# A change to a kernel

A Trainium2 kernel in raw Bass. Each change is traced through the code before it is run; then its result is given, and at the end why.

## The inputs

From the reference program:

~~~python
kernel_name = 'mk_conv_seq_d1_conv_nchw256_r2_398f8d'
_drawn_inputs = setup_inputs
def setup_inputs(seed: int=0):
    np.random.seed(seed)
    _w = jnp.asarray
    def _rec_inputs():
        import jax
        import jax.numpy as jnp
        _gk = jax.random.key(seed)
        x = -0.0002928 + 1 * jax.random.normal(jax.random.fold_in(_gk, 1), (4, 128, 32, 32), jnp.float32)
        return x
    x = _rec_inputs()
    def _L0_conv_setup():
        import jax, jax.numpy as jnp
        import numpy as np
        EPS = 1e-05
        N_GROUPS = 4
        key = jax.random.key(seed)
        ks = jax.random.split(key, 4)
        B, C, H, W = (4, 128, 32, 32)
        x = jax.random.normal(ks[0], (B, C, H, W), dtype=jnp.float32)
        gn_gamma = jnp.ones((C,), dtype=jnp.float32)
        gn_beta = jnp.zeros((C,), dtype=jnp.float32)
        w_qkv = jax.random.normal(ks[1], (3 * C, C), dtype=jnp.float32) / np.sqrt(C)
        b_qkv = jnp.zeros((3 * C,), dtype=jnp.float32)
        w_out = jax.random.normal(ks[2], (C, C), dtype=jnp.float32) / np.sqrt(C)
        b_out = jnp.zeros((C,), dtype=jnp.float32)
        return {'x': x, 'gn_gamma': gn_gamma, 'gn_beta': gn_beta, 'w_qkv': w_qkv, 'b_qkv': b_qkv, 'w_out': w_out, 'b_out': b_out}
    _L0_conv_all = _L0_conv_setup()
    _L0_conv_in = {k: v for k, v in _L0_conv_all.items() if k in ('gn_gamma', 'gn_beta', 'w_qkv', 'b_qkv', 'w_out', 'b_out')}
    del _L0_conv_all
    return {'x': x, 'L0_conv_gn_gamma': _L0_conv_in['gn_gamma'], 'L0_conv_gn_beta': _L0_conv_in['gn_beta'], 'L0_conv_w_qkv': _L0_conv_in['w_qkv'], 'L0_conv_b_qkv': _L0_conv_in['b_qkv'], 'L0_conv_w_out': _L0_conv_in['w_out'], 'L0_conv_b_out': _L0_conv_in['b_out']}
def setup_inputs(seed=0):
    import zlib
    import numpy as np
    out = dict(_drawn_inputs(seed))
    spreads = {'L0_conv_gn_gamma': (1.0, 0.2),
     'L0_conv_gn_beta': (0.0, 0.1),
     'L0_conv_b_qkv': (0.0, 0.1),
     'L0_conv_b_out': (0.0, 0.1)}
    factors = {}
    for name, (base, spread) in spreads.items():
        noise = np.random.default_rng([zlib.crc32(name.encode()), seed]).standard_normal(out[name].shape)
        drawn = base * np.exp(spread * noise) if base else spread * noise
        out[name] = jnp.asarray(drawn.astype(out[name].dtype))
    for name, factor in factors.items():
        out[name] = (out[name] * factor).astype(out[name].dtype)
    return out
~~~

## The kernel

This version passes the check below.

~~~python
import concourse.bass as bass
from concourse import mybir
from contextlib import ExitStack
def attention_kernel(nc, x, gamma, beta, w_qkv, b_qkv, w_out, b_out, out):
    fp32 = mybir.dt.float32
    fp32r = mybir.dt.float32r
    ALU = mybir.AluOpType
    ACT = mybir.ActivationFunctionType
    AX = mybir.AxisListType
    BATCHES, C, H, W = x.shape
    N = H * W
    GROUPS = 4
    CG = C // GROUPS
    EPS = 1e-5
    SCALE = float(C) ** -0.5
    HALF = 512
    HALVES = N // HALF
    BLOCKS = N // 128
    QB = HALF // 128
    KB = HALF // 128
    PAIR = BLOCKS // QB
    PJ = 6
    K0, K1, Q0, Q1, VA, VB = range(PJ)
    RING = 4
    x_v = x.rearrange("b c h w -> b c (h w)")
    out_v = out.rearrange("b c h w -> b c (h w)")
    ctx = ExitStack()
    with ctx:
        def sb(name, shape, dt=fp32):
            return ctx.enter_context(nc.sbuf_tensor(name, shape, dt))
        def ps(name, shape):
            return ctx.enter_context(nc.psum_tensor(name, shape, fp32))
        def sem(name):
            return ctx.enter_context(nc.semaphore(name))
        xs = sb("xs", [C, BATCHES * N])
        wqkv = sb("wqkv", [128, 3, C])
        wout = sb("wout", [128, C])
        vec_rows = sb("vec_rows", [6, C])
        vecs = sb("vecs", [C, 6])
        GAMMA, BETA, BQ, BK, BV, BOUT = (vecs[:, i:i + 1] for i in range(6))
        ident = sb("ident", [128, 128])
        group_mean = sb("group_mean", [128, 128])
        minus_half = sb("minus_half", [128, BATCHES])
        wq_hi, wq_lo = sb("wq_hi", [C, C], fp32r), sb("wq_lo", [C, C], fp32r)
        wk_hi, wk_lo = sb("wk_hi", [C, C], fp32r), sb("wk_lo", [C, C], fp32r)
        wout_t = sb("wout_t", [C, C])
        wv_out = sb("wv_out", [C, C])
        bq_scaled = sb("bq_scaled", [C, 1])
        out_bias = sb("out_bias", [C, 1])
        stats = sb("stats", [C, BATCHES * HALVES, 6])
        mean_var = sb("mean_var", [C, BATCHES, 2])
        dev = sb("dev", [C, BATCHES])
        spread = sb("spread", [C, BATCHES])
        var_eps = sb("var_eps", [C, BATCHES])
        rstd = sb("rstd", [C, BATCHES])
        norm_a = sb("norm_a", [C, BATCHES])
        shift = sb("shift", [C, BATCHES])
        norm_b = sb("norm_b", [C, BATCHES])
        y = sb("y", [C, N])
        y_hi, y_lo = sb("y_hi", [C, N], fp32r), sb("y_lo", [C, N], fp32r)
        y_keys = sb("y_keys", [C, N])
        q_hi, q_lo = sb("q_hi", [C, N], fp32r), sb("q_lo", [C, N], fp32r)
        k_hi, k_lo = sb("k_hi", [C, 2 * N], fp32r), sb("k_lo", [C, 2 * N], fp32r)
        v_hi, v_lo = sb("v_hi", [128, N], fp32r), sb("v_lo", [128, N], fp32r)
        neg_max = sb("neg_max", [128, BLOCKS])
        row_sum = sb("row_sum", [128, BLOCKS])
        inv_sum = sb("inv_sum", [128, BLOCKS])
        probs = sb("probs", [128, RING, N])
        pt_hi = sb("pt_hi", [128, 2, BLOCKS, HALF], fp32r)
        pt_lo = sb("pt_lo", [128, 2, BLOCKS, HALF], fp32r)
        result = sb("result", [C, 2, HALF])
        scores = ps("scores", [128, 2, N])
        turned = ps("turned", [128, 2, HALF])
        mixed = ps("mixed", [C, HALF])
        projected = ps("projected", [128, HALF])
        FIRST_BANK = (projected, mixed, turned[:, 0, :], turned[:, 1, :])
        s_x = [sem(f"x_loaded{b}") for b in range(BATCHES)]
        s_x_half = sem("second_half_of_first_x_loaded")
        s_w = sem("weights_loaded")
        s_vecs = sem("vectors_loaded")
        s_vecs_turned = sem("vectors_turned")
        s_vecs_ready = sem("vectors_ready")
        s_const = sem("constants_made")
        s_step = sem("dve_step")
        s_means = sem("channel_means_ready")
        s_gmean = sem("group_means_ready")
        s_spread = sem("channel_spreads_ready")
        s_gvar = sem("group_variances_ready")
        s_var_eps = sem("variance_eps_ready")
        s_rstd = sem("rstd_ready")
        s_norm = sem("norm_ready")
        s_wt = sem("weights_turned")
        s_wt_hi = sem("weight_heads_ready")
        s_wt_done = sem("weights_evacuated")
        s_y = sem("y_ready")
        s_y_first = sem("half_of_first_y_ready")
        s_y_hi_first = sem("half_of_first_y_head_ready")
        s_y_lo_first = sem("half_of_first_y_tail_ready")
        s_y_hi = sem("y_head_ready")
        s_y_lo = sem("y_tail_ready")
        s_y_keys = sem("y_keys_ready")
        s_pj = sem("projected_ready")
        s_pj_hi = sem("projection_head_ready")
        s_pj_lo = sem("projection_tail_ready")
        s_scores = sem("scores_ready")
        s_max = sem("max_ready")
        s_exp = sem("exp_ready")
        s_inv = sem("inv_sum_ready")
        s_probs = sem("probs_normalised")
        s_turned = sem("probs_turned")
        s_pt_hi = sem("turned_head_ready")
        s_pt_lo = sem("turned_tail_ready")
        s_mixed = sem("mixed_chunk_done")
        s_result = sem("result_ready")
        s_stored = [sem("stored_even"), sem("stored_odd")]
        s_pool = sem("pool_go")
        block_ctx = ctx.enter_context(nc.Block())
        def wait(eng, s, value):
            if isinstance(value, int) and value <= 0:
                return
            eng.wait_ge(s, value)
        @block_ctx.sync
        def _(sp):
            sp.dma_start(xs[:, 0:HALF], x_v[0, :, 0:HALF]).then_inc(s_x[0], 16)
            sp.dma_start(wqkv[:, :, :], w_qkv.rearrange("(t p) c -> p t c", p=128)).then_inc(s_w, 16)
            sp.dma_start(wout[:, :], w_out).then_inc(s_w, 16)
            for b in range(1, BATCHES):
                sp.dma_start(xs[:, b * N:(b + 1) * N], x_v[b]).then_inc(s_x[b], 16)
            def store(b, g):
                sp.wait_ge(s_result, PAIR_GROUPS * b + g + 1)
                sp.dma_start(out_v[b, :, g * HALF:(g + 1) * HALF] if isinstance(b, int) else
                             out_v[bass.ds(b, 1), :, g * HALF:(g + 1) * HALF].rearrange("b c n -> (b c) n"),
                             result[:, g, :]).then_inc(s_stored[g], 16)
            with sp.Fori(0, BATCHES) as b:
                for g in range(PAIR_GROUPS):
                    store(b, g)
            for g in range(PAIR_GROUPS):
                sp.wait_ge(s_stored[g], 16 * BATCHES)
        @block_ctx.gpsimd
        def _(pool):
            pool.memset(ident[:, :], 0.0).then_inc(s_const, 1)
            pool.memset(group_mean[:, :], 0.0).then_inc(s_const, 1)
            pool.memset(minus_half[:, :], -0.5).then_inc(s_const, 1)
            pool.wait_ge(s_const, 3)
            pool.affine_select(out=ident[:, :], in_=ident[:, :], compare_op=ALU.not_equal, fill=1.0,
                               base=0, pattern=[[-1, 128]], channel_multiplier=1).then_inc(s_const, 1)
            for g in range(GROUPS):
                pool.wait_ge(s_const, 4 + g)
                pool.memset(group_mean[g * CG:(g + 1) * CG, g * CG:(g + 1) * CG], 1.0 / CG).then_inc(s_const, 1)
            def rstd_of(lo, hi, n):
                pool.wait_ge(s_var_eps, n)
                pool.tensor_tensor(rstd[:, lo:hi], var_eps[:, lo:hi], minus_half[:, lo:hi],
                                   ALU.pow).then_inc(s_rstd, 1)
            def y_tail(c):
                pool.wait_ge(s_y_hi, c)
                pool.tensor_tensor(y_lo[:, :], y[:, :], y_hi[:, :].bitcast(fp32),
                                   ALU.subtract).then_inc(s_y_lo, 1)
            def normalise(b, i):
                pool.wait_ge(s_inv, BLOCKS * b + i + 1)
                pool.sem_inc(s_pool, 1)
                pool.tensor_scalar(probs[:, i % RING, :], probs[:, i % RING, :], inv_sum[:, i:i + 1], 1.0,
                                   ALU.mult, ALU.mult).then_inc(s_probs, 1)
            rstd_of(0, 1, 1)
            normalise(0, 0)
            normalise(0, 1)
            def steps(b, lo, hi, last=False, first=False):
                for i in range(lo, hi):
                    if i == 3:
                        y_tail(b + 1)
                    if i + 2 < BLOCKS:
                        normalise(b, i + 2)
                    elif not last:
                        normalise(b + 1, i + 2 - BLOCKS)
                    if first and i == 0:
                        rstd_of(1, BATCHES, 2)
            steps(0, 0, QB, first=True)
            with pool.Fori(0, BATCHES - 1) as b:
                steps(b, QB, BLOCKS)
                steps(b + 1, 0, QB)
            steps(BATCHES - 1, QB, BLOCKS, last=True)
        @block_ctx.scalar
        def _(act):
            act.dma_start(xs[:, HALF:N], x_v[0, :, HALF:N]).then_inc(s_x_half, 16)
            row = 0
            for v in (gamma, beta, b_qkv, b_out):
                rows = v.shape[0] // C
                act.dma_start(vec_rows[row:row + rows, :],
                              v.rearrange("(t c) -> t c", c=C)).then_inc(s_vecs, 16)
                row += rows
            def y_head(c):
                act.wait_ge(s_y, c)
                act.wait_ge(s_pj, PJ * c - PJ + Q1 + 1)
                act.activation(y_hi[:, :], y[:, :], ACT.Copy).then_inc(s_y_hi, 1)
            def keep_y(c):
                wait(act, s_y, c)
                if not isinstance(c, int) or c >= 1:
                    act.wait_ge(s_pj, PJ * c)
                act.activation(y_keys[:, :], y[:, :], ACT.Copy).then_inc(s_y_keys, 1)
            def projection_head(c, p, bank=projected):
                act.wait_ge(s_pj, PJ * c + p + 1)
                bank = bank[:, 0:HALF]
                if p in (K0, K1):
                    half = bass.ds(c % 2 * N + (p - K0) * HALF, HALF)
                    act.activation(k_hi[:, half], bank, ACT.Identity, bias=BK).then_inc(s_pj_hi, 1)
                elif p in (Q0, Q1):
                    half = bass.ds((p - Q0) * HALF, HALF)
                    act.activation(q_hi[:, half], bank, ACT.Identity,
                                   bias=bq_scaled[:, :]).then_inc(s_pj_hi, 1)
                else:
                    half = bass.ds((p - VA) * HALF, HALF)
                    act.activation(v_hi[:, half], bank, ACT.Copy).then_inc(s_pj_hi, 1)
            def exponentials(b, i):
                act.wait_ge(s_max, BLOCKS * b + i + 1)
                wait(act, s_turned, 2 * (BLOCKS * b + i - RING + 1))
                act.activation(probs[:, i % RING, :], scores[:, i % 2, :], ACT.Exp,
                               bias=neg_max[:, i:i + 1], accum_out=row_sum[:, i:i + 1]).then_inc(s_exp, 1)
            def turned_heads(b, i):
                g = i // QB
                if i % QB == 0:
                    wait(act, s_mixed, QB * (PAIR_GROUPS * b + g - 1))
                for j in range(2):
                    act.wait_ge(s_turned, 2 * (BLOCKS * b + i) + j + 1)
                    act.activation(pt_hi[:, g, j * KB:(j + 1) * KB, i % QB * 128:(i % QB + 1) * 128],
                                   turned[:, j, :].rearrange("p (k n) -> p k n", k=KB),
                                   ACT.Copy).then_inc(s_pt_hi, 1)
            act.wait_ge(s_wt, 1)
            act.activation(wq_hi[:, :], turned[:, 0, 0:C], ACT.Copy, scale=SCALE).then_inc(s_wt_hi, 1)
            act.wait_ge(s_wt, 2)
            act.activation(wk_hi[:, :], turned[:, 1, 0:C], ACT.Copy).then_inc(s_wt_hi, 1)
            for h in range(HALVES):
                half = slice(h * HALF, (h + 1) * HALF)
                act.wait_ge(s_y_first, h + 1)
                act.activation(y_hi[:, half], y[:, half], ACT.Copy).then_inc(s_y_hi_first, 1)
            act.wait_ge(s_wt_done, 3)
            for p in (K0, K1, Q0, Q1):
                projection_head(0, p, FIRST_BANK[p])
            exponentials(0, 0)
            keep_y(0)
            exponentials(0, 1)
            def steps(b, lo, hi, last=False, first=False):
                for i in range(lo, hi):
                    if i == 4:
                        projection_head(b, VB)
                    if i == 5 and not last:
                        projection_head(b + 1, K1)
                    turned_heads(b, i)
                    if i == 2:
                        projection_head(b, VA)
                    if i in (4, 5, 7) and not last:
                        projection_head(b + 1, {4: K0, 5: Q0, 7: Q1}[i])
                    if i + 2 < BLOCKS:
                        exponentials(b, i + 2)
                    elif not last:
                        exponentials(b + 1, i + 2 - BLOCKS)
                    if i == 2:
                        y_head(b + 1)
                    if i == 6 and not last:
                        keep_y(b + 1)
            steps(0, 0, QB)
            with act.Fori(0, BATCHES - 1) as b:
                steps(b, QB, BLOCKS)
                steps(b + 1, 0, QB)
            steps(BATCHES - 1, QB, BLOCKS, last=True)
        @block_ctx.vector
        def _(dve):
            steps_done = [0]
            def step(ins):
                steps_done[0] += 1
                ins.then_inc(s_step, 1)
            def own_steps():
                dve.wait_ge(s_step, steps_done[0])
            def half_stats(b, h):
                if b > 0:
                    dve.wait_ge(s_x[b], 16)
                else:
                    dve.wait_ge((s_x[0], s_x_half)[h], 16)
                step(dve.bn_stats(stats[:, b * HALVES + h, :],
                                  xs[:, b * N + h * HALF:b * N + (h + 1) * HALF]))
            def channel_stats(lo, hi):
                own_steps()
                for b in range(lo, hi):
                    mm = dve.bn_aggr(mean_var[:, b, :], stats[:, b * HALVES:(b + 1) * HALVES, :]
                                     .rearrange("p a k -> p (a k)"))
                    mm.then_inc(s_means, 1)
            def channel_spreads(lo, hi, n, sums):
                dve.wait_ge(s_gmean, n)
                step(dve.tensor_tensor(dev[:, lo:hi], mean_var[:, lo:hi, 0], sums[:, lo:hi], ALU.subtract))
                own_steps()
                step(dve.tensor_tensor(spread[:, lo:hi], dev[:, lo:hi], dev[:, lo:hi], ALU.mult))
                own_steps()
                dve.tensor_tensor(spread[:, lo:hi], spread[:, lo:hi], mean_var[:, lo:hi, 1],
                                  ALU.add).then_inc(s_spread, 1)
            def variances(lo, hi, n, sums):
                dve.wait_ge(s_gvar, n)
                dve.tensor_scalar(var_eps[:, lo:hi], sums[:, 8 + lo:8 + hi], EPS, None,
                                  ALU.add).then_inc(s_var_eps, 1)
            def coefficients(lo, hi, n, sums):
                dve.wait_ge(s_rstd, n)
                step(dve.tensor_scalar(norm_a[:, lo:hi], rstd[:, lo:hi], GAMMA, None, ALU.mult))
                own_steps()
                step(dve.tensor_tensor(shift[:, lo:hi], norm_a[:, lo:hi], sums[:, lo:hi], ALU.mult))
                own_steps()
                dve.tensor_scalar(norm_b[:, lo:hi], shift[:, lo:hi], -1.0, BETA,
                                  ALU.mult, ALU.add).then_inc(s_norm, 1)
                dve.wait_ge(s_norm, n)
            def normalised(c, source):
                if isinstance(c, int) and c == 1:
                    dve.wait_ge(s_y_lo_first, HALVES)
                else:
                    dve.wait_ge(s_y_lo, c - 1)
                dve.wait_ge(s_y_keys, c)
                dve.tensor_scalar(y[:, :], xs[:, bass.ds(source * N, N)], norm_a[:, bass.ds(source, 1)],
                                  norm_b[:, bass.ds(source, 1)], ALU.mult, ALU.add).then_inc(s_y, 1)
            def projection_tail(c, p, bank=projected):
                dve.wait_ge(s_pj_hi, PJ * c + p + 1)
                bank = bank[:, 0:HALF]
                if p in (K0, K1):
                    half = bass.ds(c % 2 * N + (p - K0) * HALF, HALF)
                    dve.scalar_tensor_tensor(out=k_lo[:, half], in0=bank, scalar=BK,
                                             in1=k_hi[:, half].bitcast(fp32), op0=ALU.add,
                                             op1=ALU.subtract).then_inc(s_pj_lo, 1)
                elif p in (Q0, Q1):
                    half = bass.ds((p - Q0) * HALF, HALF)
                    dve.scalar_tensor_tensor(out=q_lo[:, half], in0=bank, scalar=bq_scaled[:, :],
                                             in1=q_hi[:, half].bitcast(fp32), op0=ALU.add,
                                             op1=ALU.subtract).then_inc(s_pj_lo, 1)
                else:
                    half = bass.ds((p - VA) * HALF, HALF)
                    dve.tensor_tensor(v_lo[:, half], bank, v_hi[:, half].bitcast(fp32),
                                      ALU.subtract).then_inc(s_pj_lo, 1)
            def maximum(b, i):
                dve.wait_ge(s_scores, BLOCKS * b + i + 1)
                dve.tensor_reduce(neg_max[:, i:i + 1], scores[:, i % 2, :], AX.X, ALU.max,
                                  negate=True).then_inc(s_max, 1)
            def inverse_sum(b, i):
                dve.wait_ge(s_exp, BLOCKS * b + i + 1)
                dve.reciprocal(inv_sum[:, i:i + 1], row_sum[:, i:i + 1]).then_inc(s_inv, 1)
            def turned_tails(b, i):
                g = i // QB
                for j in range(2):
                    dve.wait_ge(s_pt_hi, 2 * (BLOCKS * b + i) + j + 1)
                    at = (slice(None), g, slice(j * KB, (j + 1) * KB), slice(i % QB * 128, (i % QB + 1) * 128))
                    dve.tensor_tensor(pt_lo[at], turned[:, j, :].rearrange("p (k n) -> p k n", k=KB),
                                      pt_hi[at].bitcast(fp32), ALU.subtract).then_inc(s_pt_lo, 1)
            def results(b, g):
                group = PAIR_GROUPS * b + g
                dve.wait_ge(s_mixed, QB * (group + 1))
                if not isinstance(b, int) or b >= 1:
                    dve.wait_ge(s_stored[g], 16 * b)
                dve.scalar_tensor_tensor(out=result[:, g, :], in0=mixed[:, :], scalar=out_bias[:, :],
                                         in1=xs[:, bass.ds(b * N + g * HALF, HALF)], op0=ALU.add,
                                         op1=ALU.add).then_inc(s_result, 1)
            half_stats(0, 0)
            half_stats(0, 1)
            channel_stats(0, 1)
            dve.wait_ge(s_vecs_turned, 1)
            dve.tensor_copy(vecs[:, :], scores[:, 0, 0:6]).then_inc(s_vecs_ready, 1)
            channel_spreads(0, 1, 1, projected)
            dve.wait_ge(s_wt_hi, 1)
            dve.scalar_tensor_tensor(out=wq_lo[:, :], in0=turned[:, 0, 0:C], scalar=SCALE,
                                     in1=wq_hi[:, :].bitcast(fp32), op0=ALU.mult,
                                     op1=ALU.subtract).then_inc(s_wt_done, 1)
            variances(0, 1, 1, projected)
            dve.wait_ge(s_wt_hi, 2)
            dve.tensor_tensor(wk_lo[:, :], turned[:, 1, 0:C], wk_hi[:, :].bitcast(fp32),
                              ALU.subtract).then_inc(s_wt_done, 1)
            dve.wait_ge(s_vecs_ready, 1)
            dve.tensor_scalar(bq_scaled[:, :], BQ, SCALE, None, ALU.mult).then_inc(s_wt_done, 1)
            dve.wait_ge(s_wt, 3)
            dve.tensor_copy(wout_t[:, :], mixed[:, 0:C]).then_inc(s_wt_done, 1)
            coefficients(0, 1, 1, projected)
            for h in range(HALVES):
                half = slice(h * HALF, (h + 1) * HALF)
                dve.tensor_scalar(y[:, half], xs[:, half], norm_a[:, 0:1], norm_b[:, 0:1],
                                  ALU.mult, ALU.add).then_inc(s_y_first, 1)
            for h in range(HALVES):
                half = slice(h * HALF, (h + 1) * HALF)
                dve.wait_ge(s_y_hi_first, h + 1)
                dve.tensor_tensor(y_lo[:, half], y[:, half], y_hi[:, half].bitcast(fp32),
                                  ALU.subtract).then_inc(s_y_lo_first, 1)
            half_stats(1, 0)
            projection_tail(0, K0, FIRST_BANK[K0])
            projection_tail(0, K1, FIRST_BANK[K1])
            projection_tail(0, Q0, FIRST_BANK[Q0])
            projection_tail(0, Q1, FIRST_BANK[Q1])
            half_stats(1, 1)
            half_stats(2, 0)
            maximum(0, 0)
            dve.wait_ge(s_wt, 4)
            dve.tensor_copy(wv_out[:, :], scores[:, 1, 0:C]).then_inc(s_wt_done, 1)
            dve.tensor_tensor(out_bias[:, :], scores[:, 1, C:C + 1], BOUT, ALU.add).then_inc(s_wt_done, 1)
            inverse_sum(0, 0)
            half_stats(2, 1)
            maximum(0, 1)
            half_stats(3, 0)
            inverse_sum(0, 1)
            half_stats(3, 1)
            channel_stats(1, BATCHES)
            def steps(b, lo, hi, last=False, first=False):
                for i in range(lo, hi):
                    ahead = (b, i + 2) if i + 2 < BLOCKS else (b + 1, i + 2 - BLOCKS)
                    if i == 4:
                        projection_tail(b, VB)
                    if i == 5 and not last:
                        projection_tail(b + 1, K1)
                    if i + 2 < BLOCKS or not last:
                        maximum(*ahead)
                    turned_tails(b, i)
                    if i == 2:
                        projection_tail(b, VA)
                    if i in (4, 5, 7) and not last:
                        projection_tail(b + 1, {4: K0, 5: Q0, 7: Q1}[i])
                    if i + 2 < BLOCKS or not last:
                        inverse_sum(*ahead)
                    if first and i == 0:
                        channel_spreads(1, BATCHES, 2, mixed)
                        variances(1, BATCHES, 2, mixed)
                    if first and i == 1:
                        coefficients(1, BATCHES, 2, mixed)
                    if i == 2:
                        normalised(b + 1, (b + 1) % BATCHES)
                    if i == 3 and not first:
                        results(b - 1, 1)
                    if i == 7:
                        results(b, 0)
            steps(0, 0, QB, first=True)
            with dve.Fori(0, BATCHES - 1) as b:
                steps(b, QB, BLOCKS)
                steps(b + 1, 0, QB)
            steps(BATCHES - 1, QB, BLOCKS, last=True)
            results(BATCHES - 1, 1)
        @block_ctx.tensor
        def _(pe):
            def group_means(lo, hi, sums):
                pe.wait_ge(s_means, hi)
                pe.matmul(sums[:, lo:hi], group_mean[:, :], mean_var[:, lo:hi, 0],
                          start=True, stop=True).then_inc(s_gmean, 1)
            def group_variances(lo, hi, n, sums):
                pe.wait_ge(s_spread, n)
                pe.matmul(sums[:, 8 + lo:8 + hi], group_mean[:, :], spread[:, lo:hi],
                          start=True, stop=True).then_inc(s_gvar, 1)
            def split_product(to, w_hi, w_lo, m_hi, m_lo):
                pe.matmul(to, w_hi, m_hi, start=True, stop=False)
                pe.matmul(to, w_hi, m_lo, start=False, stop=False)
                return pe.matmul(to, w_lo, m_hi, start=False, stop=True)
            def projection(c, p, bank=projected):
                if bank is projected:
                    wait(pe, s_pj_lo, PJ * c + p)
                if p == K0 and not isinstance(c, int):
                    pe.wait_ge(s_y_lo, c)
                if p in (K0, K1, Q0, Q1):
                    h = (p - K0) % 2
                    w_hi, w_lo = (wk_hi, wk_lo) if p in (K0, K1) else (wq_hi, wq_lo)
                    half = slice(h * HALF, (h + 1) * HALF)
                    mm = split_product(bank[:, 0:HALF], w_hi[:, :], w_lo[:, :], y_hi[:, half], y_lo[:, half])
                else:
                    if p == VA:
                        pe.wait_ge(s_y_keys, c + 1)
                    for j in range(KB):
                        key = ((p - VA) * KB + j) * 128
                        mm = pe.matmul(projected[:, j * 128:(j + 1) * 128], y_keys[:, key:key + 128],
                                       wv_out[:, :], start=True, stop=True)
                mm.then_inc(s_pj, 1)
            def block_scores(b, i):
                if i == 0:
                    pe.wait_ge(s_pj_lo, PJ * b + Q0 + 1)
                if i == QB:
                    pe.wait_ge(s_pj_lo, PJ * b + Q1 + 1)
                wait(pe, s_exp, BLOCKS * b + i - 1)
                query = slice(i * 128, (i + 1) * 128)
                keys = [bass.ds(b % 2 * N + h * HALF, HALF) for h in range(HALVES)]
                to = [scores[:, i % 2, h * HALF:(h + 1) * HALF] for h in range(HALVES)]
                for h in range(HALVES):
                    pe.matmul(to[h], q_hi[:, query], k_hi[:, keys[h]], start=True, stop=False)
                    pe.matmul(to[h], q_hi[:, query], k_lo[:, keys[h]], start=False, stop=False)
                for h in range(HALVES):
                    mm = pe.matmul(to[h], q_lo[:, query], k_hi[:, keys[h]], start=False, stop=True)
                mm.then_inc(s_scores, 1)
            def turn(b, i):
                pe.wait_ge(s_probs, BLOCKS * b + i + 1)
                for j in range(2):
                    wait(pe, s_pt_lo, 2 * (BLOCKS * b + i - 1) + j + 1)
                    for k in range(KB):
                        key = (j * KB + k) * 128
                        mm = pe.transpose(turned[:, j, k * 128:(k + 1) * 128],
                                          probs[:, i % RING, key:key + 128], ident[:, :])
                    mm.then_inc(s_turned, 1)
            def mix(b, g, chunk):
                group = PAIR_GROUPS * b + g
                if chunk == 0:
                    wait(pe, s_result, group)
                if chunk % 2 == 0:
                    pe.wait_ge(s_pt_lo, 2 * (QB * group + QB - 1) + chunk // 2 + 1)
                    if g == 0:
                        pe.wait_ge(s_pj_lo, PJ * b + (VA, VB)[chunk // 2] + 1)
                for k in range(PAIR * chunk, PAIR * (chunk + 1)):
                    channels = slice(k * 128, (k + 1) * 128)
                    pe.matmul(mixed[:, :], v_hi[:, channels], pt_hi[:, g, k, :], start=(k == 0), stop=False)
                    pe.matmul(mixed[:, :], v_hi[:, channels], pt_lo[:, g, k, :], start=False, stop=False)
                    mm = pe.matmul(mixed[:, :], v_lo[:, channels], pt_hi[:, g, k, :], start=False,
                                   stop=(k == BLOCKS - 1))
                mm.then_inc(s_mixed, 1)
            pe.wait_ge(s_const, 4 + GROUPS)
            pe.wait_ge(s_vecs, 64)
            pe.transpose(scores[:, 0, 0:6], vec_rows[:, :], ident[0:6, 0:6]).then_inc(s_vecs_turned, 1)
            group_means(0, 1, projected)
            pe.wait_ge(s_w, 32)
            pe.transpose(turned[:, 0, 0:C], wqkv[:, 0, :], ident[:, :]).then_inc(s_wt, 1)
            pe.transpose(turned[:, 1, 0:C], wqkv[:, 1, :], ident[:, :]).then_inc(s_wt, 1)
            pe.transpose(mixed[:, 0:C], wout[:, :], ident[:, :]).then_inc(s_wt, 1)
            group_variances(0, 1, 1, projected)
            pe.wait_ge(s_norm, 1)
            pe.wait_ge(s_wt_done, 4)
            pe.wait_ge(s_y_lo_first, 1)
            projection(0, K0, FIRST_BANK[K0])
            pe.wait_ge(s_y_lo_first, 2)
            for p in (K1, Q0, Q1):
                projection(0, p, FIRST_BANK[p])
            pe.matmul(scores[:, 1, 0:C], wqkv[:, 2, :], wout_t[:, :], start=True, stop=True)
            pe.matmul(scores[:, 1, C:C + 1], wout_t[:, :], BV, start=True, stop=True).then_inc(s_wt, 1)
            block_scores(0, 0)
            pe.wait_ge(s_wt_done, 6)
            block_scores(0, 1)
            def steps(b, lo, hi, last=False, first=False):
                for i in range(lo, hi):
                    if first and i == 0:
                        group_means(1, BATCHES, mixed)
                    if i + 2 < BLOCKS:
                        block_scores(b, i + 2)
                    elif not last:
                        block_scores(b + 1, i + 2 - BLOCKS)
                    turn(b, i)
                    if first and i == 0:
                        group_variances(1, BATCHES, 2, mixed)
                    if i == 2:
                        projection(b, VA)
                    if i in (4, 5, 7) and not last:
                        projection(b + 1, {4: K0, 5: Q0, 7: Q1}[i])
                    if i >= QB:
                        mix(b, 0, i - QB)
                    elif not first:
                        mix(b - 1, 1, i)
                    if i == 3:
                        projection(b, VB)
                    if i == 4 and not last:
                        projection(b + 1, K1)
            steps(0, 0, QB, first=True)
            with pe.Fori(0, BATCHES - 1) as b:
                steps(b, QB, BLOCKS)
                steps(b + 1, 0, QB)
            steps(BATCHES - 1, QB, BLOCKS, last=True)
            for chunk in range(QB):
                mix(BATCHES - 1, 1, chunk)
PAIR_GROUPS = 2
_INS = ['x', 'L0_conv_gn_gamma', 'L0_conv_gn_beta', 'L0_conv_w_qkv', 'L0_conv_b_qkv', 'L0_conv_w_out',
        'L0_conv_b_out']
def kernel(**inputs):
    import numpy as _np
    import concourse.bacc as _bacc
    from concourse import mybir as _mybir
    from concourse.bass_utils import run_bass_kernel_spmd as _run
    nc = _bacc.Bacc("TRN2", target_bir_lowering=False, num_devices=1)
    arrays, args = {}, []
    for name in _INS:
        a = _np.ascontiguousarray(inputs[name])
        arrays[f"in_{name}_dram"] = a
        args.append(nc.dram_tensor(f"in_{name}_dram", a.shape, _mybir.dt.from_np(a.dtype), kind="ExternalInput").ap())
    shape = inputs['x'].shape
    args.append(nc.dram_tensor("out_0_dram", shape, _mybir.dt.float32, kind="ExternalOutput").ap())
    attention_kernel(nc, *args)
    r = _run(nc, [arrays], core_ids=[0])
    return r.results[0]["out_0_dram"]
~~~

## The check

Each version is built for the chip and then run in the instruction-level simulator with its race detector on. The run must end, and the outputs must be finite and agree with the reference within bounds. A version can fail by a data race, a semaphore race, a deadlock, NaN or inf, wrong values, a read of memory that it has not written, or a refusal by the build. The simulator fills memory that was never written with NaN and refuses most reads of bytes that still belong to an earlier tile.

## Change 1, to the kernel above

~~~diff
--- before.py
+++ after.py
@@ -1,7 +1,7 @@
 import concourse.bass as bass
 from concourse import mybir
 from contextlib import ExitStack
-def attention_kernel(nc, x, gamma, beta, w_qkv, b_qkv, w_out, b_out, out):
+def attention_kernel(nc, x, vectors, weights, out):
     fp32 = mybir.dt.float32
     fp32r = mybir.dt.float32r
     ALU = mybir.AluOpType
@@ -33,17 +33,15 @@
         def sem(name):
             return ctx.enter_context(nc.semaphore(name))
         xs = sb("xs", [C, BATCHES * N])
-        wqkv = sb("wqkv", [128, 3, C])
-        wout = sb("wout", [128, C])
-        vec_rows = sb("vec_rows", [6, C])
         vecs = sb("vecs", [C, 6])
         GAMMA, BETA, BQ, BK, BV, BOUT = (vecs[:, i:i + 1] for i in range(6))
+        ws = sb("ws", [128, 4, C])
+        WQ_T, WK_T, WV, WOUT_T = (ws[:, i, :] for i in range(4))
         ident = sb("ident", [128, 128])
         group_mean = sb("group_mean", [128, 128])
         minus_half = sb("minus_half", [128, BATCHES])
         wq_hi, wq_lo = sb("wq_hi", [C, C], fp32r), sb("wq_lo", [C, C], fp32r)
         wk_hi, wk_lo = sb("wk_hi", [C, C], fp32r), sb("wk_lo", [C, C], fp32r)
-        wout_t = sb("wout_t", [C, C])
         wv_out = sb("wv_out", [C, C])
         bq_scaled = sb("bq_scaled", [C, 1])
         out_bias = sb("out_bias", [C, 1])
@@ -78,8 +76,6 @@
         s_x_half = sem("second_half_of_first_x_loaded")
         s_w = sem("weights_loaded")
         s_vecs = sem("vectors_loaded")
-        s_vecs_turned = sem("vectors_turned")
-        s_vecs_ready = sem("vectors_ready")
         s_const = sem("constants_made")
         s_step = sem("dve_step")
         s_means = sem("channel_means_ready")
@@ -89,9 +85,10 @@
         s_var_eps = sem("variance_eps_ready")
         s_rstd = sem("rstd_ready")
         s_norm = sem("norm_ready")
-        s_wt = sem("weights_turned")
-        s_wt_hi = sem("weight_heads_ready")
-        s_wt_done = sem("weights_evacuated")
+        s_w_hi = sem("weight_heads_ready")
+        s_w_lo = sem("weight_tails_ready")
+        s_wv = sem("folded_weights_ready")
+        s_wv_out = sem("folded_weights_taken")
         s_y = sem("y_ready")
         s_y_first = sem("half_of_first_y_ready")
         s_y_hi_first = sem("half_of_first_y_head_ready")
@@ -122,8 +119,7 @@
         @block_ctx.sync
         def _(sp):
             sp.dma_start(xs[:, 0:HALF], x_v[0, :, 0:HALF]).then_inc(s_x[0], 16)
-            sp.dma_start(wqkv[:, :, :], w_qkv.rearrange("(t p) c -> p t c", p=128)).then_inc(s_w, 16)
-            sp.dma_start(wout[:, :], w_out).then_inc(s_w, 16)
+            sp.dma_start(ws[:, :, :], weights.rearrange("p (t c) -> p t c", t=4)).then_inc(s_w, 16)
             for b in range(1, BATCHES):
                 sp.dma_start(xs[:, b * N:(b + 1) * N], x_v[b]).then_inc(s_x[b], 16)
             def store(b, g):
@@ -171,7 +167,7 @@
                         normalise(b, i + 2)
                     elif not last:
                         normalise(b + 1, i + 2 - BLOCKS)
-                    if first and i == 0:
+                    if first and i == 1:
                         rstd_of(1, BATCHES, 2)
             steps(0, 0, QB, first=True)
             with pool.Fori(0, BATCHES - 1) as b:
@@ -181,18 +177,16 @@
         @block_ctx.scalar
         def _(act):
             act.dma_start(xs[:, HALF:N], x_v[0, :, HALF:N]).then_inc(s_x_half, 16)
-            row = 0
-            for v in (gamma, beta, b_qkv, b_out):
-                rows = v.shape[0] // C
-                act.dma_start(vec_rows[row:row + rows, :],
-                              v.rearrange("(t c) -> t c", c=C)).then_inc(s_vecs, 16)
-                row += rows
+            act.dma_start(vecs[:, :], vectors).then_inc(s_vecs, 16)
             def y_head(c):
                 act.wait_ge(s_y, c)
                 act.wait_ge(s_pj, PJ * c - PJ + Q1 + 1)
                 act.activation(y_hi[:, :], y[:, :], ACT.Copy).then_inc(s_y_hi, 1)
             def keep_y(c):
-                wait(act, s_y, c)
+                if isinstance(c, int):
+                    act.wait_ge(s_y_first, HALVES)
+                else:
+                    act.wait_ge(s_y, c)
                 if not isinstance(c, int) or c >= 1:
                     act.wait_ge(s_pj, PJ * c)
                 act.activation(y_keys[:, :], y[:, :], ACT.Copy).then_inc(s_y_keys, 1)
@@ -223,31 +217,31 @@
                     act.activation(pt_hi[:, g, j * KB:(j + 1) * KB, i % QB * 128:(i % QB + 1) * 128],
                                    turned[:, j, :].rearrange("p (k n) -> p k n", k=KB),
                                    ACT.Copy).then_inc(s_pt_hi, 1)
-            act.wait_ge(s_wt, 1)
-            act.activation(wq_hi[:, :], turned[:, 0, 0:C], ACT.Copy, scale=SCALE).then_inc(s_wt_hi, 1)
-            act.wait_ge(s_wt, 2)
-            act.activation(wk_hi[:, :], turned[:, 1, 0:C], ACT.Copy).then_inc(s_wt_hi, 1)
+            act.wait_ge(s_w, 16)
+            act.activation(wq_hi[:, :], WQ_T, ACT.Copy, scale=SCALE).then_inc(s_w_hi, 1)
+            act.activation(wk_hi[:, :], WK_T, ACT.Copy).then_inc(s_w_hi, 1)
+            act.wait_ge(s_norm, 1)
             for h in range(HALVES):
                 half = slice(h * HALF, (h + 1) * HALF)
-                act.wait_ge(s_y_first, h + 1)
-                act.activation(y_hi[:, half], y[:, half], ACT.Copy).then_inc(s_y_hi_first, 1)
-            act.wait_ge(s_wt_done, 3)
+                act.activation(y_hi[:, half], xs[:, half], ACT.Identity, scale=norm_a[:, 0:1],
+                               bias=norm_b[:, 0:1]).then_inc(s_y_hi_first, 1)
+            act.wait_ge(s_w_lo, 3)
             for p in (K0, K1, Q0, Q1):
                 projection_head(0, p, FIRST_BANK[p])
             exponentials(0, 0)
+            exponentials(0, 1)
             keep_y(0)
-            exponentials(0, 1)
             def steps(b, lo, hi, last=False, first=False):
                 for i in range(lo, hi):
                     if i == 4:
                         projection_head(b, VB)
-                    if i == 5 and not last:
-                        projection_head(b + 1, K1)
+                    if i in (5, 6) and not last:
+                        projection_head(b + 1, {5: K1, 6: Q0}[i])
                     turned_heads(b, i)
                     if i == 2:
                         projection_head(b, VA)
-                    if i in (4, 5, 7) and not last:
-                        projection_head(b + 1, {4: K0, 5: Q0, 7: Q1}[i])
+                    if i in (4, 7) and not last:
+                        projection_head(b + 1, {4: K0, 7: Q1}[i])
                     if i + 2 < BLOCKS:
                         exponentials(b, i + 2)
                     elif not last:
@@ -342,32 +336,28 @@
                     at = (slice(None), g, slice(j * KB, (j + 1) * KB), slice(i % QB * 128, (i % QB + 1) * 128))
                     dve.tensor_tensor(pt_lo[at], turned[:, j, :].rearrange("p (k n) -> p k n", k=KB),
                                       pt_hi[at].bitcast(fp32), ALU.subtract).then_inc(s_pt_lo, 1)
-            def results(b, g):
+            def results(b, g, bank=mixed):
                 group = PAIR_GROUPS * b + g
                 dve.wait_ge(s_mixed, QB * (group + 1))
                 if not isinstance(b, int) or b >= 1:
                     dve.wait_ge(s_stored[g], 16 * b)
-                dve.scalar_tensor_tensor(out=result[:, g, :], in0=mixed[:, :], scalar=out_bias[:, :],
+                dve.scalar_tensor_tensor(out=result[:, g, :], in0=bank[:, :], scalar=out_bias[:, :],
                                          in1=xs[:, bass.ds(b * N + g * HALF, HALF)], op0=ALU.add,
                                          op1=ALU.add).then_inc(s_result, 1)
             half_stats(0, 0)
             half_stats(0, 1)
             channel_stats(0, 1)
-            dve.wait_ge(s_vecs_turned, 1)
-            dve.tensor_copy(vecs[:, :], scores[:, 0, 0:6]).then_inc(s_vecs_ready, 1)
             channel_spreads(0, 1, 1, projected)
-            dve.wait_ge(s_wt_hi, 1)
-            dve.scalar_tensor_tensor(out=wq_lo[:, :], in0=turned[:, 0, 0:C], scalar=SCALE,
+            dve.wait_ge(s_w_hi, 1)
+            dve.scalar_tensor_tensor(out=wq_lo[:, :], in0=WQ_T, scalar=SCALE,
                                      in1=wq_hi[:, :].bitcast(fp32), op0=ALU.mult,
-                                     op1=ALU.subtract).then_inc(s_wt_done, 1)
+                                     op1=ALU.subtract).then_inc(s_w_lo, 1)
             variances(0, 1, 1, projected)
-            dve.wait_ge(s_wt_hi, 2)
-            dve.tensor_tensor(wk_lo[:, :], turned[:, 1, 0:C], wk_hi[:, :].bitcast(fp32),
-                              ALU.subtract).then_inc(s_wt_done, 1)
-            dve.wait_ge(s_vecs_ready, 1)
-            dve.tensor_scalar(bq_scaled[:, :], BQ, SCALE, None, ALU.mult).then_inc(s_wt_done, 1)
-            dve.wait_ge(s_wt, 3)
-            dve.tensor_copy(wout_t[:, :], mixed[:, 0:C]).then_inc(s_wt_done, 1)
+            dve.wait_ge(s_w_hi, 2)
+            dve.tensor_tensor(wk_lo[:, :], WK_T, wk_hi[:, :].bitcast(fp32),
+                              ALU.subtract).then_inc(s_w_lo, 1)
+            dve.wait_ge(s_vecs, 16)
+            dve.tensor_scalar(bq_scaled[:, :], BQ, SCALE, None, ALU.mult).then_inc(s_w_lo, 1)
             coefficients(0, 1, 1, projected)
             for h in range(HALVES):
                 half = slice(h * HALF, (h + 1) * HALF)
@@ -378,17 +368,17 @@
                 dve.wait_ge(s_y_hi_first, h + 1)
                 dve.tensor_tensor(y_lo[:, half], y[:, half], y_hi[:, half].bitcast(fp32),
                                   ALU.subtract).then_inc(s_y_lo_first, 1)
-            half_stats(1, 0)
+            dve.wait_ge(s_wv, 1)
+            dve.tensor_copy(wv_out[:, :], scores[:, 1, 0:C]).then_inc(s_wv_out, 1)
+            dve.tensor_tensor(out_bias[:, :], scores[:, 1, C:C + 1], BOUT, ALU.add).then_inc(s_wv_out, 1)
             projection_tail(0, K0, FIRST_BANK[K0])
             projection_tail(0, K1, FIRST_BANK[K1])
             projection_tail(0, Q0, FIRST_BANK[Q0])
             projection_tail(0, Q1, FIRST_BANK[Q1])
+            half_stats(1, 0)
             half_stats(1, 1)
+            maximum(0, 0)
             half_stats(2, 0)
-            maximum(0, 0)
-            dve.wait_ge(s_wt, 4)
-            dve.tensor_copy(wv_out[:, :], scores[:, 1, 0:C]).then_inc(s_wt_done, 1)
-            dve.tensor_tensor(out_bias[:, :], scores[:, 1, C:C + 1], BOUT, ALU.add).then_inc(s_wt_done, 1)
             inverse_sum(0, 0)
             half_stats(2, 1)
             maximum(0, 1)
@@ -401,21 +391,26 @@
                     ahead = (b, i + 2) if i + 2 < BLOCKS else (b + 1, i + 2 - BLOCKS)
                     if i == 4:
                         projection_tail(b, VB)
+                    if i == 6 and not last:
+                        projection_tail(b + 1, Q0)
+                        turned_tails(b, i)
+                    if i + 2 < BLOCKS or not last:
+                        maximum(*ahead)
                     if i == 5 and not last:
                         projection_tail(b + 1, K1)
-                    if i + 2 < BLOCKS or not last:
-                        maximum(*ahead)
-                    turned_tails(b, i)
+                    if i != 6 or last:
+                        turned_tails(b, i)
                     if i == 2:
                         projection_tail(b, VA)
-                    if i in (4, 5, 7) and not last:
-                        projection_tail(b + 1, {4: K0, 5: Q0, 7: Q1}[i])
+                    if i in (4, 7) and not last:
+                        projection_tail(b + 1, {4: K0, 7: Q1}[i])
                     if i + 2 < BLOCKS or not last:
                         inverse_sum(*ahead)
                     if first and i == 0:
                         channel_spreads(1, BATCHES, 2, mixed)
+                    if first and i == 1:
                         variances(1, BATCHES, 2, mixed)
-                    if first and i == 1:
+                    if first and i == 2:
                         coefficients(1, BATCHES, 2, mixed)
                     if i == 2:
                         normalised(b + 1, (b + 1) % BATCHES)
@@ -428,7 +423,7 @@
                 steps(b, QB, BLOCKS)
                 steps(b + 1, 0, QB)
             steps(BATCHES - 1, QB, BLOCKS, last=True)
-            results(BATCHES - 1, 1)
+            results(BATCHES - 1, 1, projected)
         @block_ctx.tensor
         def _(pe):
             def group_means(lo, hi, sums):
@@ -485,9 +480,9 @@
                         mm = pe.transpose(turned[:, j, k * 128:(k + 1) * 128],
                                           probs[:, i % RING, key:key + 128], ident[:, :])
                     mm.then_inc(s_turned, 1)
-            def mix(b, g, chunk):
+            def mix(b, g, chunk, bank=mixed):
                 group = PAIR_GROUPS * b + g
-                if chunk == 0:
+                if chunk == 0 and bank is mixed:
                     wait(pe, s_result, group)
                 if chunk % 2 == 0:
                     pe.wait_ge(s_pt_lo, 2 * (QB * group + QB - 1) + chunk // 2 + 1)
@@ -495,78 +490,83 @@
                         pe.wait_ge(s_pj_lo, PJ * b + (VA, VB)[chunk // 2] + 1)
                 for k in range(PAIR * chunk, PAIR * (chunk + 1)):
                     channels = slice(k * 128, (k + 1) * 128)
-                    pe.matmul(mixed[:, :], v_hi[:, channels], pt_hi[:, g, k, :], start=(k == 0), stop=False)
-                    pe.matmul(mixed[:, :], v_hi[:, channels], pt_lo[:, g, k, :], start=False, stop=False)
-                    mm = pe.matmul(mixed[:, :], v_lo[:, channels], pt_hi[:, g, k, :], start=False,
+                    pe.matmul(bank[:, :], v_hi[:, channels], pt_hi[:, g, k, :], start=(k == 0), stop=False)
+                    pe.matmul(bank[:, :], v_hi[:, channels], pt_lo[:, g, k, :], start=False, stop=False)
+                    mm = pe.matmul(bank[:, :], v_lo[:, channels], pt_hi[:, g, k, :], start=False,
                                    stop=(k == BLOCKS - 1))
                 mm.then_inc(s_mixed, 1)
             pe.wait_ge(s_const, 4 + GROUPS)
-            pe.wait_ge(s_vecs, 64)
-            pe.transpose(scores[:, 0, 0:6], vec_rows[:, :], ident[0:6, 0:6]).then_inc(s_vecs_turned, 1)
             group_means(0, 1, projected)
-            pe.wait_ge(s_w, 32)
-            pe.transpose(turned[:, 0, 0:C], wqkv[:, 0, :], ident[:, :]).then_inc(s_wt, 1)
-            pe.transpose(turned[:, 1, 0:C], wqkv[:, 1, :], ident[:, :]).then_inc(s_wt, 1)
-            pe.transpose(mixed[:, 0:C], wout[:, :], ident[:, :]).then_inc(s_wt, 1)
             group_variances(0, 1, 1, projected)
+            pe.wait_ge(s_w, 16)
+            pe.wait_ge(s_vecs, 16)
+            pe.matmul(scores[:, 1, 0:C], WV, WOUT_T, start=True, stop=True)
+            pe.matmul(scores[:, 1, C:C + 1], WOUT_T, BV, start=True, stop=True).then_inc(s_wv, 1)
             pe.wait_ge(s_norm, 1)
-            pe.wait_ge(s_wt_done, 4)
+            pe.wait_ge(s_w_lo, 2)
             pe.wait_ge(s_y_lo_first, 1)
             projection(0, K0, FIRST_BANK[K0])
             pe.wait_ge(s_y_lo_first, 2)
             for p in (K1, Q0, Q1):
                 projection(0, p, FIRST_BANK[p])
-            pe.matmul(scores[:, 1, 0:C], wqkv[:, 2, :], wout_t[:, :], start=True, stop=True)
-            pe.matmul(scores[:, 1, C:C + 1], wout_t[:, :], BV, start=True, stop=True).then_inc(s_wt, 1)
             block_scores(0, 0)
-            pe.wait_ge(s_wt_done, 6)
+            pe.wait_ge(s_wv_out, 2)
             block_scores(0, 1)
             def steps(b, lo, hi, last=False, first=False):
                 for i in range(lo, hi):
+                    scored = (b, i + 2) if i + 2 < BLOCKS else (b + 1, i + 2 - BLOCKS)
+                    ahead = i + 2 < BLOCKS or not last
+                    if i == 6 and not last:
+                        projection(b + 1, Q0)
+                    elif ahead:
+                        block_scores(*scored)
+                    if i == 5 and not last:
+                        projection(b + 1, K1)
+                    turn(b, i)
                     if first and i == 0:
                         group_means(1, BATCHES, mixed)
-                    if i + 2 < BLOCKS:
-                        block_scores(b, i + 2)
-                    elif not last:
-                        block_scores(b + 1, i + 2 - BLOCKS)
-                    turn(b, i)
-                    if first and i == 0:
+                    if first and i == 1:
                         group_variances(1, BATCHES, 2, mixed)
                     if i == 2:
                         projection(b, VA)
-                    if i in (4, 5, 7) and not last:
-                        projection(b + 1, {4: K0, 5: Q0, 7: Q1}[i])
+                    if i in (4, 7) and not last:
+                        projection(b + 1, {4: K0, 7: Q1}[i])
                     if i >= QB:
                         mix(b, 0, i - QB)
                     elif not first:
                         mix(b - 1, 1, i)
+                    if i == 6 and ahead:
+                        block_scores(*scored)
                     if i == 3:
                         projection(b, VB)
-                    if i == 4 and not last:
-                        projection(b + 1, K1)
             steps(0, 0, QB, first=True)
             with pe.Fori(0, BATCHES - 1) as b:
                 steps(b, QB, BLOCKS)
                 steps(b + 1, 0, QB)
             steps(BATCHES - 1, QB, BLOCKS, last=True)
             for chunk in range(QB):
-                mix(BATCHES - 1, 1, chunk)
+                mix(BATCHES - 1, 1, chunk, projected)
 PAIR_GROUPS = 2
-_INS = ['x', 'L0_conv_gn_gamma', 'L0_conv_gn_beta', 'L0_conv_w_qkv', 'L0_conv_b_qkv', 'L0_conv_w_out',
-        'L0_conv_b_out']
+_N = 'L0_conv_'
 def kernel(**inputs):
     import numpy as _np
     import concourse.bacc as _bacc
     from concourse import mybir as _mybir
     from concourse.bass_utils import run_bass_kernel_spmd as _run
+    x = _np.ascontiguousarray(inputs['x'])
+    c = x.shape[1]
+    wq, wk, wv = _np.asarray(inputs[_N + 'w_qkv']).reshape(3, c, c)
+    bq, bk, bv = _np.asarray(inputs[_N + 'b_qkv']).reshape(3, c)
+    vectors = _np.ascontiguousarray(_np.stack(
+        [inputs[_N + 'gn_gamma'], inputs[_N + 'gn_beta'], bq, bk, bv, inputs[_N + 'b_out']], axis=1))
+    weights = _np.ascontiguousarray(_np.concatenate(
+        [wq.T, wk.T, wv, _np.asarray(inputs[_N + 'w_out']).T], axis=1))
     nc = _bacc.Bacc("TRN2", target_bir_lowering=False, num_devices=1)
     arrays, args = {}, []
-    for name in _INS:
-        a = _np.ascontiguousarray(inputs[name])
+    for name, a in (("x", x), ("vectors", vectors), ("weights", weights)):
         arrays[f"in_{name}_dram"] = a
         args.append(nc.dram_tensor(f"in_{name}_dram", a.shape, _mybir.dt.from_np(a.dtype), kind="ExternalInput").ap())
-    shape = inputs['x'].shape
-    args.append(nc.dram_tensor("out_0_dram", shape, _mybir.dt.float32, kind="ExternalOutput").ap())
+    args.append(nc.dram_tensor("out_0_dram", x.shape, _mybir.dt.float32, kind="ExternalOutput").ap())
     attention_kernel(nc, *args)
     r = _run(nc, [arrays], core_ids=[0])
     return r.results[0]["out_0_dram"]
~~~

### Trace

1. Hunks in order.
- Inputs become `x`, `vectors` [128,6] and `weights` [128,512]; `ws`, `WQ_T`, `WK_T`, `WV`, `WOUT_T` replace `wqkv`, `wout`, `vec_rows`, `wout_t`.
- Semaphores `s_vecs_turned`, `s_vecs_ready`, `s_wt*` go; `s_w_hi`, `s_w_lo`, `s_wv`, `s_wv_out` come.
- SP issues one weight DMA. Pool takes `rstd_of(1, ...)` at i=1.
- ACT loads `vecs`, splits weights from SBUF, computes the first `y_hi` from `xs` after `s_norm`, and moves `keep_y(0)` and Q0.
- DVE drops evacuations, moves the `wv_out` copy, variances, coefficients and Q0/K1 tails; the final `results` reads `projected`.
- PE drops transposes, moves the fold, Q0, K1 and group statistics; the last mix goes to `projected`.
- The host packs arrays.

2. Packing. `stack(axis=1)` gives columns gamma, beta, bq, bk, bv, bout, the order of `vecs`. `concatenate(axis=1)` gives wq.T, wk.T, wv, w_out.T, matching `ws[:, 0..3]`. `wv_out = WV.T @ WOUT_T` has the same operands as before. Each DMA raises its semaphore to 16, and the waits ask for 16.

3. Who orders `vecs`? DVE waits `s_vecs` 16 before `BQ`, hence before `GAMMA` and `BETA`. PE waits it before `BV`. ACT reads `BK` after `s_w_lo` 3, whose third increment follows the DVE wait. `BOUT` is read after that wait in DVE's stream.

4. Weight splits. ACT waits `s_w` 16; DVE reads `WQ_T` after `s_w_hi` 1 and `WK_T` after 2. PE waits `s_w_lo` 2 before K0, which covers `wq_lo` and `wk_lo`. `bq_scaled` is read by ACT after `s_w_lo` 3, and by DVE after `s_pj_hi` 3, which follows that ACT wait.

5. First `y_hi`. ACT now runs `act.wait_ge(s_norm, 1)` and reads `xs`, `norm_a`, `norm_b`. The `xs` halves reach ACT through DVE's statistics waits and the chain to `s_norm`. The activation's pointer scale and bias are legal.

6. What did the removed `act.wait_ge(s_y_first, h + 1)` also carry? DVE writes y half 0 (`s_y_first` 1) and y half 1 (2). It then runs `dve.wait_ge(s_y_hi_first, h + 1)` and reads `y[:, half]` for `y_lo`. Formerly ACT's increment of `s_y_hi_first` followed its wait for y, so DVE's own write was complete. Now ACT's increment depends on `s_norm` only.

7. Does some other wait cover those y bytes? Between y half 0 and its y_lo read stand the y half 1 op and the wait on `s_y_hi_first` 1. Between y half 1 and its read stand y_lo half 0 and the wait on `s_y_hi_first` 2. Neither waits on `s_y_first`. The only waiter left is `keep_y(0)` on ACT, which comes after projections that themselves need `y_lo`. So nothing orders the pair except the DVE queue.

8. Is the queue enough? The Trainium skill's page on VectorE says its drain does not make a same-engine read-after-write safe, and treats it as needing a semaphore. It also measured that one intervening DVE op hid the stale read, and one stands between here, so values may well be right. The detector, however, looks for an ordering. The old kernel put `dve.wait_ge(s_vecs_ready, 1)` in DVE's own stream although several DVE ops already stood between the `vecs` copy and `BQ`, and it uses `own_steps()` and `dve.wait_ge(s_norm, n)` for similar pairs. An intervening op was therefore not relied upon there. This pair stays open.

9. `wv_out` fold: PE writes `scores[:, 1, ...]` bank 2, and DVE reads after `s_wv` 1. `block_scores(0, 0)` uses `scores[:, 0]`, other banks. `block_scores(0, 1)` waits `s_wv_out` 2. `out_bias` reaches the later DVE `results` through that PE wait and the scores.

10. Batch statistics. `group_means` writes `mixed` after `turn(0, 0)`; DVE `channel_spreads` follows at i=0, PE `group_variances` at i=1 waits `s_spread` 2. DVE's variances at i=1 follow `inverse_sum(0, 3)`, which Pool's `normalise(0, 3)` needs before `rstd_of` at i=1. Coefficients at i=2 wait `s_rstd` 2. The first mix into `mixed` waits `s_pt_lo` 7, from DVE ops issued after coefficients had waited its own `s_norm` 2. No cycle.

11. Main loop, b=0, `s_pj` order: VA 5, VB 6, K0 7, K1 8, Q0 9, Q1 10. At i=5 PE runs scores(7), K1, turn; ACT takes K1's head before turned_heads; DVE runs maximum(7), then K1's tail. At i=6 PE's Q0 waits `s_pj_lo` 8, then turn(6), mix, scores(1,0), which waits 9. DVE runs Q0's tail, turned_tails(6), then the maximum, matching. Q0 overwrites q columns 0..511, last used by scores(0,3). Later b are the same with offsets of 6.

12. Last mix: `projected` was last read by VB's tail, whose `s_pj_lo` mix(3,0,2) awaited on PE. `results(3, 1, projected)` waits `s_mixed` 32. In the earlier groups `mixed` still awaits `s_result`. This closes.

13. Weighing: data flow, counts and ordering across engines hold. One fault remains: `y_lo` reads `y` with no wait on `s_y_first`, so a read-after-write on VectorE is unordered on every schedule. It is met at the first `y_lo`, before the projections. The forecast is a data race; the doubt is whether the detector accepts queue order there.

Verdict before the run: it fails with a data race (chance of passing: 17 in 100).

### Result

The version failed with a data race.

~~~text
RaceCondition: Single-core race (core 0)
READ(y) without proper synchronization with prior op WRITE(y) which is DVE instruction #14, but this READ is only synchronized with DVE instructions through #13.
Prior Instruction I-519 : DVE TensorScalarPtr wait:S[norm_ready]>=1 out=[dt.float32@y_set:[[1024, 128], [1, 512]]] in=[dt.float32@xs_set:[[4096, 128], [1, 512]], dt.float32@norm_a_set:[[4, 128], [1, 1]], dt.float32@norm_b_set:[[4, 128], [1, 1]]] op0=AluOpType.mult reverse0=False op1=AluOpType.add reverse1=False apply_transpose=False is_tensor_scalar_addr=False is_scalar_tensor_tensor=False is_tensor_tensor_scan=False negate_second_output=False  update:S[half_of_first_y_ready]++1
Current Instruction I-522 : DVE TensorTensor wait:S[half_of_first_y_head_ready]>=1 out=[dt.float32r@y_lo_set:[[1024, 128], [1, 512]]] in=[dt.float32@y_set:[[1024, 128], [1, 512]], dt.float32@y_hi_set:[[1024, 128], [1, 512]]] op=AluOpType.subtract  update:S[half_of_first_y_tail_ready]++1
~~~

## Trying a fix

Steps 6 to 8 found this. I-519, the write of `y` that raises `half_of_first_y_ready`, is DVE #14; I-522 reads `y` for `y_lo` synchronised only through #13. A repair that keeps ACT's early `y_hi` is VectorE's own wait on `s_y_first`.

~~~diff
--- before.py
+++ after.py
@@ -366,4 +366,5 @@
             for h in range(HALVES):
                 half = slice(h * HALF, (h + 1) * HALF)
+                dve.wait_ge(s_y_first, h + 1)
                 dve.wait_ge(s_y_hi_first, h + 1)
                 dve.tensor_tensor(y_lo[:, half], y[:, half], y_hi[:, half].bitcast(fp32),
~~~

Each `y_lo` half now waits for the count raised by the write of the same `y` half. Both increments precede the loop in the same DVE stream, so no deadlock arises, and the second follows the one that the first wait counts, so no semaphore race does. The remaining risk is a fault hidden behind the first, in the moved Q0 and K1 steps or the last mix into `projected`; their counts close on paper. Chance of passing: 88 in 100.

The patched version passed the check.

The run confirms that the wait closes the race, and that no fault hidden behind it showed under this check; the patched version was not run on a chip. It is a cure: each `y_lo` half waits for its own `y` write. It gives up only DVE's freedom to start that read before the write completes; ACT still computes `y_hi` from `xs` early. No run tested the other hunks alone.

## Why change 1 failed

The rule, from the message: a DVE read must be synchronized with the earlier DVE write, and issue order on the queue does not count. Before the change, ACT's wait on `s_y_first` came ahead of its increment of `s_y_hi_first`, so DVE's wait on that increment also proved `y` written.

On a chip, by the Trainium skill's measurement, one intervening DVE op removed the stale read; one stands between in each half here, so harm is unlikely.

The trace in hindsight. The forecast before the first run, a data race, was right. Steps 6 and 7 decided it, and they hold: the removed ACT wait had protected DVE's own read of `y`, and no other wait covers it. Step 8's open doubt, whether the detector accepts DVE queue order with one op between, is settled by the message: it does not. The inference there from the old kernel's own-stream waits was indirect, but the message bears it out. The trace named no second fault, and the patched version's run showed none.

To carry over. When a change makes another engine compute from an earlier source instead of a producer's output, check what else that engine's removed wait ordered, such as the producer's own later read, and whether another wait, by the producer on its own write or elsewhere, now covers it.
